# A change to a kernel

A Trainium2 kernel in Tile. Each change is traced through the code before it is run; then its result is given, and at the end why.

## The inputs

From the reference program:

~~~python
kernel_name = 'mk_xattn_seq_d1_seqx_r2_4a6faf'
~~~

The reference program's inputs, by name, type and shape:

~~~text
x: float32 [2, 2048, 512]
ctx_1024: float32 [2, 77, 512]
L0_xattn_enc_in_w: float32 [1536, 512]
L0_xattn_enc_in_b: float32 [1536]
L0_xattn_enc_out_w: float32 [512, 512]
L0_xattn_enc_out_b: float32 [512]
L0_xattn_enc_ff1_w: float32 [2048, 512]
L0_xattn_enc_ff1_b: float32 [2048]
L0_xattn_enc_ff2_w: float32 [512, 2048]
L0_xattn_enc_ff2_b: float32 [512]
L0_xattn_enc_n1_s: float32 [512]
L0_xattn_enc_n1_b: float32 [512]
L0_xattn_enc_n2_s: float32 [512]
L0_xattn_enc_n2_b: float32 [512]
L0_xattn_enc_rel: float32 [256, 16]
L0_xattn_dec_sa_in_w: float32 [1536, 512]
L0_xattn_dec_sa_in_b: float32 [1536]
L0_xattn_dec_sa_out_w: float32 [512, 512]
L0_xattn_dec_sa_out_b: float32 [512]
L0_xattn_dec_ca_in_w: float32 [1536, 512]
L0_xattn_dec_ca_in_b: float32 [1536]
L0_xattn_dec_ca_out_w: float32 [512, 512]
L0_xattn_dec_ca_out_b: float32 [512]
L0_xattn_dec_ff1_w: float32 [2048, 512]
L0_xattn_dec_ff1_b: float32 [2048]
L0_xattn_dec_ff2_w: float32 [512, 2048]
L0_xattn_dec_ff2_b: float32 [512]
L0_xattn_dec_n1_s: float32 [512]
L0_xattn_dec_n1_b: float32 [512]
L0_xattn_dec_n2_s: float32 [512]
L0_xattn_dec_n2_b: float32 [512]
L0_xattn_dec_n3_s: float32 [512]
L0_xattn_dec_n3_b: float32 [512]
L0_xattn_dec_rel_self: float32 [256, 16]
L0_xattn_dec_rel_cross: float32 [256, 16]
~~~

## The kernel

This version passes the check below. Parts that the changes do not touch are left out, as marked.

~~~python
import math
from contextlib import ExitStack
import concourse.bass as bass
import concourse.tile as tile
from concourse import mybir
from concourse.bass import ts
# ... lines 7 to 12 stand in the diff
PSUM = bass.MemoryType.PSUM
DRAM = bass.MemoryType.DRAM
P = 128
B, T, S, D = 2, 2048, 77, 512
H, HD, DFF = 16, 32, 2048
NC = D // P
NF = DFF // P
HC = P // HD
MB = 512
NMB = T // MB
TB = MB // P
EPS = 1e-6
SCALE = 1.0 / math.sqrt(HD)
NEG = -1e30
LOWEST = -3.0e38
_VECS = [
    ("enc_n1_s", D), ("enc_n1_b", D), ("enc_n2_s", D), ("enc_n2_b", D),
    ("dec_n1_s", D), ("dec_n1_b", D), ("dec_n2_s", D), ("dec_n2_b", D),
    ("dec_n3_s", D), ("dec_n3_b", D),
    ("enc_in_b", 3 * D), ("dec_sa_in_b", 3 * D), ("dec_ca_in_b", 3 * D),
    ("enc_ff1_b", DFF), ("dec_ff1_b", DFF),
]
_COL, NVEC = {}, 0
for _n, _w in _VECS:
    _COL[_n] = NVEC
    NVEC += _w // P
_ROWS = ["enc_bv", "enc_out_b", "enc_ff2_b", "sa_bv", "dec_sa_out_b", "ca_bv", "dec_ca_out_b", "dec_ff2_b"]
# ... lines 40 to 45 stand in the diff
    x, src = ins["x"], ins["ctx_1024"]
    out_rows = out.rearrange("b (m t p) d -> b m p t d", p=P, t=TB)
    x_rows = x.rearrange("b (m t p) d -> b m p t d", p=P, t=TB)
    def wchunk(name, c0, n=D):
        return ins[name][:, c0 : c0 + n].rearrange("(c p) o -> p c o", p=P)
    const = ctx.enter_context(tc.tile_pool(name="const", bufs=1))
    dram = ctx.enter_context(tc.tile_pool(name="dram", bufs=1, space=DRAM))
    ident = const.tile([P, P], F32, name="ident")
    make_identity(nc, ident)
    mhalf = const.tile([P, TB], F32, name="mhalf")
    qbias = const.tile([P, NC], F32, name="qbias")
    nc.gpsimd.memset(mhalf, -0.5)
    vecs = const.tile([P, NVEC], F32, name="vecs")
    ckT_d = dram.tile([P, NC, B * S], F32, name="ckT_d")
    cv_d = dram.tile([S, B, D], F32, name="cv_d")
    def vec(name, i):
        c = _COL[name] + i
        return vecs[:, c : c + 1]
    def row_into(t, name):
        i = _ROWS.index(name)
        nc.sync.dma_start(t, ins["rows"][i : i + 1, :].to_broadcast([P, D]))
    tz = [dram.tile([H, RB + 1, LT], F32, name=f"tz{m}", tag=f"tz{m}") for m in (0, 2)]
    tz.insert(1, None)
    tzg = [dram.tile([P + 1, LT], F32, name=f"tzg{g}", tag=f"tzg{g}") for g in range(NC)]
    def make_bias(m, rel, v):
        nc.vector.memset(v[:, m, :], 0.0)
        nc.vector.tensor_scalar(v[:, m, P : P + NREL], rel[:, m, :], rel[:, m, 0:1], None, ALU.subtract)
        nc.sync.dma_start(tz[m][:, :RB, :], v[:, m : m + 1, :].to_broadcast([H, RB, LT]))
    def self_load(rel):
        for r in range(HC):
            table = ins["rel"][1].rearrange("(g r) u -> r g u", r=HC)[r : r + 1, :, :P]
            nc.sync.dma_start(rel[r * RB : (r + 1) * RB], table.to_broadcast([RB, NC, P]))
    def self_bias(rel, v, g):
        nc.vector.tensor_scalar(v[:, g, P : 2 * P], rel[:, g, :], rel[:, g, 0:1], None, ALU.subtract)
        nc.sync.dma_start(tzg[g][:P, :], v[:, g, :])
    def bias_tile(dst, m, nq, nk, off, h0=0, step=1):
        flat = tz[m].rearrange("h b t -> h (b t)")[h0::step]
        for r0 in range(0, nq, RB):
            n = min(RB, nq - r0)
            o = off - r0
            skew = flat[:, o : o + RB * (LT - 1)].rearrange("h (b u) -> b h u", u=LT - 1)
# ... lines 87 to 104 left out
    y1 = [
        [dram.tile([P, TB, D], F32, name=f"y1_{b}_{m}", tag=f"y1_{b}_{m}") for m in range(NMB)]
# ... lines 107 to 109 left out
    with (
        tc.tile_pool(name="ac", bufs=1) as ac,
        tc.tile_pool(name="asb", bufs=1) as sb,
        tc.tile_pool(name="asm", bufs=3) as sm,
        tc.tile_pool(name="aps", bufs=1, space=PSUM) as ps,
        tc.manual_schedule(),
    ):
        kT = ac.tile([P, NC, T], F32, name="kT")
# ... lines 118 to 122 left out
        pts_all = ac.tile([P, 8, HC * P], F32, name="pts")
# ... lines 124 to 127 left out
        count = {"bank": 0, "banks": 7, "pts": 0, "oT": 0, "mm": 0}
        def bank():
            i = count["bank"] % count["banks"]
            count["bank"] += 1
            return psum[:, i, :]
        def in_turn(what, tile):
            i = count[what] % tile.shape[1]
            count[what] += 1
            return tile[:, i, :]
        def rows4(r):
            return slice(r * HD, (r + 1) * HD)
        nTs, qTs, ots, sums_of = {}, {}, {}, {}
        wbig, xs, xr = {}, {}, {}
        def small_w(c0, name="dec_sa_in_wT"):
            w = sb.tile([P, NC, P], F32, name="wqk", tag="wqk", bufs=2)
            nc.sync.dma_start(w, wchunk(name, c0, P))
            return w
        def big_w(kind, b, m):
            if wbig.get("is") != (kind, b, m):
# ... lines 147 to 152 left out
        def q_job(b, m, g):
            def run(w):
                mm = bank()
                for c in range(NC):
                    nc.tensor.matmul(mm, w[:, c, :], nTs[b, m][:, c, :], start=(c == 0), stop=(c == NC - 1))
                q = sb.tile([P, MB], F32, name="q", tag="q", bufs=3)
                nc.vector.tensor_scalar(q, mm, vec("dec_sa_in_b", g), SCALE, ALU.add, ALU.mult)
                qTs[b, m, g] = q
            return lambda: small_w(g * P), run, True
        def k_job(b, m, g):
            def run(w):
                mm = bank()
                for c in range(NC):
                    nc.tensor.matmul(mm, w[:, c, :], nTs[b, m][:, c, :], start=(c == 0), stop=(c == NC - 1))
                d, bi = kT[:, g, ts(m, MB)], vec("dec_sa_in_b", NC + g)
# ... lines 168 to 172 left out
        def v_job(b, m, t):
            def run(w):
                mm = bank()
# ... lines 176 to 181 left out
        def out_job(b, m, t):
            def run(w):
                x1 = xr.pop((b, m, t))
                mm = bank()
# ... lines 186 to 192 left out
        def residual_load(b, m, t, place=None):
            x1 = sb.tile([P, D], F32, name="xr", tag="xr", bufs=2) if place is None else place
# ... lines 195 to 202 left out
        def norm_load(b, m, t, place=None):
            x1 = sb.tile([P, D], F32, name="xt", tag="xt", bufs=2) if place is None else place
            nc.sync.dma_start(x1, x_rows[b, m, :, t, :])
            xs[b, m, t] = x1
        def norm_stats(b, m, t):
            x1 = xs[b, m, t]
            st = sm.tile([P, 6], F32, name="bnst", tag="bnst")
            mv = sm.tile([P, 2], F32, name="bnmv", tag="bnmv")
            nc.vector.bn_stats(st, x1)
            nc.vector.bn_aggr(mv, st)
            rs = sm.tile([P, 2], F32, name="rstd", tag="rstd")
# ... lines 214 to 216 left out
        def norm_center(b, m, t):
            x1, mv, rs = xs[b, m, t]
            xs[b, m, t] = x1
            engine = nc.gpsimd if (b, m) != (0, 0) else nc.vector
            engine.tensor_scalar(x1, x1, mv[:, 0:1], rs[:, 1:2], ALU.subtract, ALU.mult)
        def norm_turn(b, m, t, apart=False):
            xn = xs.pop((b, m, t))
# ... lines 224 to 226 left out
            pts = [bank()] * NC
            if apart:
                pts[0] = bank()
            for c in range(NC):
                nc.tensor.transpose(pts[c][:, ts(c, P)], xn[:, ts(c, P)], ident)
            for c in range(NC):
                d, pt = nT[:, c, ts(t, P)], pts[c]
# ... lines 234 to 238 left out
        def pieces(i):
# ... lines 240 to 244 left out
            out, k0 = [], 0
            for s in sizes:
                out.append((k0, s))
                k0 += s
            return out
        units = [(b, m, g, t) for b in range(B) for m in range(NMB) for g in range(NC) for t in range(TB)]
        stream = [(n, k0, kn) for n, u in enumerate(units) for k0, kn in pieces(u[1] * TB + u[3])]
        state = {}
        biases = {}
        def load_bias(b, m, g):
            bi = sb.tile([P, HC, 2 * P], F32, name="bias", tag="bias", bufs=2)
            flat = tzg[g].rearrange("a t -> (a t)")
            for r0 in range(0, P, RB):
                o = P - 1 - r0
                heads = flat[o : o + P * LT].rearrange("(h x) -> h x", x=RB * LT)
                skew = heads[:, : RB * (LT - 1)].rearrange("h (b u) -> b h u", u=LT - 1)
                nc.sync.dma_start(bi[r0 : r0 + RB], skew[:, :, : 2 * P])
            biases[b, m, g] = bi
        def probabilities(n):
            w = (units[n][1] + 1) * MB
            at = END - HC * w if n % 2 else 0
            return [pp[:, at + r * w : at + (r + 1) * w] for r in range(HC)]
        late_exps = []
        def exps(k):
            for _ in range(min(k, len(late_exps))):
                late_exps.pop(0)[1]()
        def scores(n, k0, kn):
            b, m, g, t = units[n]
            i = m * TB + t
# ... lines 274 to 280 stand in the diff
                if t == 0:
                    sums_of[b, m, g] = sm.tile([P, TB, HC], F32, name="sums", tag="sums")
            st = state[n]
            last = k0 + kn == i + 1
            q = qTs[b, m, g]
            banks = [bank() for _ in range(HC)]
            for r in range(HC):
                nc.tensor.matmul(
                    banks[r][:, : kn * P], q[rows4(r), ts(t, P)], kT[rows4(r), g, k0 * P : (k0 + kn) * P],
                    start=True, stop=True,
                )
            far = max(0, kn - 2) if last else kn
            col = st["col"]
            for r in range(HC):
                p, s, c = st["p"][r], banks[r], col
                if far:
                    nc.vector.tensor_scalar(
                        p[:, k0 * P : (k0 + far) * P], s[:, : far * P], 1.0, None, ALU.mult, ALU.max,
                        accum_out=st["mx"][:, r, c : c + 1],
                    )
                    c += 1
                if last:
                    w = (kn - far) * P
                    nc.vector.tensor_tensor_reduce(
                        p[:, (i + 1) * P - w : (i + 1) * P], s[:, far * P : kn * P],
                        biases[b, m, g][:, r, 2 * P - w :], 1.0, LOWEST, ALU.add, ALU.max,
                        accum_out=st["mx"][:, r, c : c + 1],
                    )
                    c += 1
            st["col"] = c
            if not last:
                return
            nc.vector.tensor_reduce(st["nm"], st["mx"][:, :, :c], AX.X, ALU.max, negate=True)
            for r in range(HC):
                p, nm, to = st["p"][r][:, : (i + 1) * P], st["nm"][:, r : r + 1], sums_of[b, m, g][:, t, r : r + 1]
                def run(p=p, nm=nm, to=to):
                    nc.scalar.activation(p, p, AF.Exp, bias=nm, accum_out=to)
                if m:
# ... lines 319 to 326 stand in the diff
                ks = range(k0, k0 + kn)
                if first:
                    loads += [[(n, k, r) for k in ks] for r in range(HC)]
                else:
                    loads += [[(n, k, r) for r in range(HC)] for k in ks]
            for o, load in enumerate(loads):
                pt = bank()
                pts = in_turn("pts", pts_all).rearrange("p (x q) -> p x q", q=P)
                for x, (n, k, r) in enumerate(load):
# ... lines 336 to 342 stand in the diff
                if o == min(3, len(loads) - 1):
                    exps(1)
            exps(1)
        def values(n, k0, kn):
            b, m, g, t = units[n]
            i = m * TB + t
            for k in range(k0, k0 + kn):
                ot = psum[:, 7, :].rearrange("p (t q) -> p t q", q=P)
                for r in range(HC):
                    nc.tensor.matmul(
                        ot[rows4(r), t, :], vv[:, k, ts(g * HC + r, HD)], got.pop((n, k, r)),
                        start=(k == 0), stop=(k == i),
                    )
# ... lines 356 to 369 stand in the diff
                nc.sync.dma_start(d[:, :, a, :].rearrange("r t q -> t r q"), rt[ts(a, RB), :])
            yield
            rb = sm.tile([P, TB, HC, HD], F32, name="rirows", tag="rirows", bufs=1).rearrange("p t r d -> p (t r d)")
            rows = d[:, :TB].rearrange("r t a q -> r (t a q)")
            for r in range(HC):
                nc.sync.dma_start(rb[rows4(r), :], rows[r : r + 1, :].to_broadcast([HD, MB]))
            yield
# ... lines 377 to 383 stand in the diff
            yield
            rb = bank()
            flat = rows.rearrange("p t r d -> p (t r d)")
            for t in range(TB):
                nc.tensor.transpose(rb[:, ts(t, P)], flat[:, ts(t, P)], ident)
            nc.vector.tensor_tensor(ots[b, m, g], rb, ots[b, m, g], ALU.mult)
            yield
        def encoder():
            NS = B * S
            at = [HC * MB * 2]
            def area(width, parts=P, n=None):
                o = at[0] if n is None else n
                if n is None:
                    at[0] += width
                return pp[:parts, o : o + width]
            def chunks(a):
                return a.rearrange("p (c n) -> p c n", c=NC)
            nTa = chunks(area(NC * NS))
            o0 = at[0]
            qTa, kTa, oTa = chunks(area(NC * NS)), chunks(area(NC * NS)), chunks(area(NC * NS))
            vva = area(B * D, S).rearrange("p (b d) -> p b d", b=B)
            eba = area(H * S, S).rearrange("p (h k) -> p h k", h=H)
            pra = [area(H * S, S), area(H * S, S, 2 * HC * MB - 2048)]
            row = area(D, S)
# ... lines 408 to 417 left out
            def load_row(name):
                i = _ROWS.index(name)
                nc.sync.dma_start(row, ins["rows"][i : i + 1, :].to_broadcast([S, D]))
# ... lines 421 to 424 left out
            def stats():
                for b in range(B):
                    st = sm.tile([P, 6], F32, name="bnst", tag="bnst")
                    mv = sm.tile([P, 2], F32, name="emv", tag="emv", bufs=2)
                    nc.vector.bn_stats(st[:S], e[:, b, :])
                    nc.vector.bn_aggr(mv[:S], st[:S])
                    rs = sm.tile([P, 2], F32, name="ers", tag="ers", bufs=2)
# ... lines 432 to 434 left out
            def center(b):
                mv, rs = keep.pop(("norm", b))
                xn = pra[0][:, ts(b, D)]
                nc.vector.tensor_scalar(xn, e[:, b, :], mv[:S, 0:1], rs[:S, 1:2], ALU.subtract, ALU.mult)
                return xn
            def turned(b, xn, n=None):
                pt = bank()
                for c in range(NC):
                    nc.tensor.transpose(pt[:, ts(c, P)][:, :S], xn[:, ts(c, P)], ident[:S, :S])
# ... lines 444 to 446 left out
                        nc.vector.tensor_copy(d, s)
                    else:
                        nc.vector.tensor_scalar(d, s, vec(f"enc_{n}_s", c), vec(f"enc_{n}_b", c), ALU.mult, ALU.add)
            def project(w, done, f0=0):
                for o in range(NC):
                    mm = bank()
                    for c in range(NC):
                        nc.tensor.matmul(
                            mm[:, :NS], w[:, c, ts(o, P)], nTa[:, c, :], start=(c == 0), stop=(c == NC - 1)
                        )
                    done(f0 + o, mm[:, :NS])
            def rows_of(xT, f0, b, w, add, dst):
                mm = bank()
                for c in range(NC):
                    nc.tensor.matmul(
                        mm[:S, :], xT[:, f0 + c, ts(b, S)], w[:, c, :], start=(c == 0), stop=(c == NC - 1)
                    )
                nc.vector.tensor_tensor(dst, mm[:S, :], add, ALU.add)
            def score(b):
                banks = [bank() for _ in range(HC)]
                for g in range(NC):
                    for r in range(HC):
                        nc.tensor.matmul(
                            banks[r][:S, ts(g, S)], qTa[rows4(r), g, ts(b, S)], kTa[rows4(r), g, ts(b, S)],
# ... lines 471 to 477 stand in the diff
                    nc.vector.tensor_tensor(pr[:, r], s, by_r[:, r], ALU.add)
                nc.vector.tensor_reduce(mx[:S], pr, AX.X, ALU.max)
                nc.gpsimd.tensor_tensor(
                    pr, pr, mx[:S, :, :, None].to_broadcast([S, HC, NC, S]), ALU.subtract
                )
            def exp(b):
# ... lines 484 to 490 stand in the diff
            def turn_p(b):
                pr = pra[b].rearrange("p (r g k) -> p r g k", r=HC, g=NC)
                for g in range(NC):
                    pt = bank()
                    for r in range(HC):
                        nc.tensor.transpose(pt[:S, ts(r, S)], pr[:, r, g, :], ident[:S, :S])
                    nc.vector.tensor_copy(ptsa[:, ts(g, HC * S)], pt[:S, : HC * S])
            def times_v(b):
                ot = bank()
                for g in range(NC):
                    for r in range(HC):
                        h = g * HC + r
                        nc.tensor.matmul(
                            ot[rows4(r), ts(g, S)], vva[:, b, ts(h, HD)], ptsa[:, h * S : (h + 1) * S],
                            start=True, stop=True,
                        )
                nc.vector.tensor_copy(oTa[:, :, ts(b, S)], ot[:, : NC * S].rearrange("p (g k) -> p g k", k=S))
            def relu(f, mm):
                nc.vector.tensor_scalar(hTa[:, f, :], mm, vec("enc_ff1_b", f), 0.0, ALU.add, ALU.max)
            def add_row():
                for b in range(B):
                    nc.gpsimd.tensor_tensor(e[:, b, :], e[:, b, :], row, ALU.add)
            nc.sync.dma_start(e, src.rearrange("b s d -> s b d"))
            def stage():
# ... lines 515 to 521 left out
            yield lambda: [turned(b, keep.pop(b), "n1") for b in range(B)]
# ... lines 523 to 570 left out
            yield lambda: [turned(b, keep.pop(b), "n2") for b in range(B)]
            def first(i):
# ... lines 573 to 577 left out
            for i in range(NC):
                yield lambda i=i: first(i)
            def second(i):
                for o in range(NC):
                    mm = bank()[:, :NS]
# ... lines 583 to 591 left out
            yield lambda: [turned(b, e[:, b, :]) for b in range(B)]
# ... lines 593 to 601 left out
        def norm_stages(y, n, row, place, done):
            keep = {}
            def stats():
                st = sm.tile([P, 6], F32, name="bnst", tag="bnst")
                mv = sm.tile([P, 2], F32, name="cmv", tag="cmv", bufs=4)
                rs = sm.tile([P, 3], F32, name="crs", tag="crs", bufs=4)
# ... lines 608 to 619 left out
            def turned():
                xn, pt, dst = keep["xn"], bank(), done()
                for c in range(NC):
                    nc.tensor.transpose(pt[:, ts(c, P)], xn[:, ts(c, P)], ident)
# ... lines 624 to 626 left out
            return stats, center, turned, add
        def q_group(o, w, nT, dst):
            mm = bank()
# ... lines 630 to 632 left out
        def attend_stages(q, kTc, v, y, biased, pr, pts, place, w_o, bi=None):
# ... lines 634 to 636 left out
            def score():
                mx = sm.tile([P, NC, HC], F32, name="cmx", tag="cmx", bufs=3)
                banks = [bank() for _ in range(HC)]
                for g in range(NC):
                    for r in range(HC):
                        nc.tensor.matmul(
                            banks[r][:, ts(g, S)], q(g)[rows4(r)], kTc[rows4(r), g, :], start=True, stop=True
                        )
                for r in range(HC):
                    s = banks[r][:, : NC * S].rearrange("p (g k) -> p g k", k=S)
# ... lines 647 to 650 left out
                    nc.vector.tensor_reduce(mx[:, :, r], s, AX.X, ALU.max)
                    nc.vector.tensor_tensor(d, s, mx[:, :, r, None].to_broadcast([P, NC, S]), ALU.subtract)
            def exp():
                nc.scalar.activation(pr, pr, AF.Exp)
            def sums():
                su = sm.tile([P, H], F32, name="csu", tag="csu", bufs=2)
                ri = sm.tile([P, H], F32, name="cri", tag="cri", bufs=2)
                nc.vector.tensor_reduce(su, prh, AX.X, ALU.add)
                nc.vector.reciprocal(ri, su)
                keep["ri"] = ri
            def normalize():
                ri = keep["ri"]
                nc.gpsimd.tensor_tensor(prh, prh, ri[:, :, None].to_broadcast([P, H, S]), ALU.mult)
            def turned():
                for g in range(NC):
                    pt = bank()
                    for r in range(HC):
                        nc.tensor.transpose(pt[:S, ts(r, P)], prh[:, g * HC + r, :], ident)
                    nc.scalar.copy(pts(g), pt[:S, :])
            def times_v():
                ot = bank()
                for g in range(NC):
                    for r in range(HC):
                        h = g * HC + r
                        nc.tensor.matmul(
                            ot[rows4(r), ts(g, P)], v[:, ts(h, HD)], pts(g)[:, ts(r, P)], start=True, stop=True
                        )
                keep["oT"], keep["bank"] = place(), ot
                nc.scalar.copy(keep["oT"], ot)
            def out():
                mm, oT = bank(), keep["oT"]
# ... lines 682 to 684 left out
            return score, exp, sums, normalize, turned, times_v, out, keep
        def first_cross():
# ... lines 687 to 692 left out
            prs = [pp[:, o + 4096 + i * H * S : o + 4096 + (i + 1) * H * S] for i in range(2)]
            o += 4096 + 2 * H * S
# ... lines 695 to 700 left out
            rows = {"dec_ca_out_b": kT[:, 0, 3 * MB :], "dec_ff2_b": kT[:, 3, 3 * MB :]}
            oT, xn = kT[:, 1, 3 * MB :], kT[:, 2, 3 * MB :]
            def pts(g):
                return kT[:S, g, 2 * MB : 3 * MB]
            def loads():
                for t in range(TB):
                    nc.sync.dma_start(ys[t], y1[0][0][:, t, :])
                for n, row in rows.items():
                    i = _ROWS.index(n)
                    nc.sync.dma_start(row, ins["rows"][i : i + 1, :].to_broadcast([P, D]))
# ... lines 711 to 717 left out
            at(0, loads)
            at(5, more_loads)
            for t in range(TB):
                y = lambda t=t: ys[t]
                fs = norm_stages(
                    y, "n2", rows["dec_ca_out_b"], lambda: xn, lambda t=t: nT[:, :, ts(t, P)]
# ... lines 724 to 728 left out
            for t in range(TB):
                y = lambda t=t: ys[t]
                fs = attend_stages(
                    lambda g, t=t: qT[:, g, ts(t, P)], kTc, vc, y, t < 2, prs[t % 2], pts, lambda: oT, wo
# ... lines 733 to 735 left out
                fs = norm_stages(y, "n3", rows["dec_ff2_b"], lambda: xn, lambda: slab)
# ... lines 737 to 743 left out
        blocks = [(b, m) for b in range(B) for m in range(NMB)]
        NU = NC * TB
        jobs = {n: [] for n in range(-1, len(units) + NU)}
        light = {n: [] for n in range(-1, len(units) + NU)}
        ahead = {n: [] for n in range(-1, len(units) + NU)}
        late = {n: [] for n in light}
        for x, (b, m) in enumerate(blocks):
            u = x * NU
            first = m == 0
            jobs[max(u - 5, -1)].append(q_job(b, m, 0))
            jobs[max(u - 4, -1)].append(k_job(b, m, 0))
            jobs[(u + 1 if first else u - 3 + (x == 1)) if x else -1].append(v_job(b, m, 0))
            jobs[(u + 2 if first else u - 2 + (x == 1)) if x else 1].append(v_job(b, m, 1))
            jobs[u + 3 if first else u + 1].append(v_job(b, m, 2))
            jobs[u + 4 if first else u + 2].append(v_job(b, m, 3))
# ... lines 759 to 763 left out
            for t in range(TB):
                end = x == len(blocks) - 1
                jobs[u + NU + (2 if end else 7) + t].append(out_job(b, m, t))
                if not end:
                    light[u + NU + 6 + t].append(lambda b=b, m=m, t=t: residual(b, m, t))
                elif t < 2:
                    light[u + NU - 1].append(lambda b=b, m=m, t=t: residual(b, m, t))
                if x:
                    light[u - NU + 5 + t].append(lambda b=b, m=m, t=t: norm_load(b, m, t))
                    ahead[u - NU + 6 + t].append(lambda b=b, m=m, t=t: norm_stats(b, m, t))
                    ahead[u - NU + 6 + t].append(lambda b=b, m=m, t=t: norm_center(b, m, t))
                    light[u - NU + 7 + t].append(lambda b=b, m=m, t=t: norm_turn(b, m, t))
            for g in range(NC):
                apart = not (x == len(blocks) - 1 and g >= NC - 2)
                d = spread(b, m, g) if apart else divide(b, m, g)
                for k in range(4 if apart else 2):
                    light[u + g * TB + TB + k].append(lambda d=d: next(d, None))
                at = u + g * TB - 3
                light[max(at, -1)].append(lambda b=b, m=m, g=g: load_bias(b, m, g))
        for t in range(TB):
            norm_load(0, 0, t, {2: pp[:, :D], 3: pp[:, 10624 : 10624 + D]}.get(t))
            if t == 0:
                nc.sync.dma_start(vecs, ins["vecs"])
        relg = kT[:, 1, MB : 2 * MB].rearrange("p (g u) -> p g u", u=P)
        vg = kT[:, 0, MB:].rearrange("p (g u) -> p g u", u=LT)
# ... lines 789 to 791 left out
        def load_next():
            while len(loaded) < min(len(queue), ran[0] + (5 if ran[0] < 4 else 3)):
# ... lines 794 to 799 left out
        v = pp[:H, 13056 : 13056 + 3 * LT].rearrange("h (m u) -> h m u", u=LT)
        nc.gpsimd.memset(vg[:, :, :P], 0.0)
        nc.gpsimd.memset(vg[:, :, 2 * P :], NEG)
        rel = pp[:H, 12288 : 12288 + 3 * NREL].rearrange("h (m u) -> h m u", u=NREL)
        nc.sync.dma_start(rel, ins["rel"].rearrange("m h u -> h m u"))
        def warm(k):
            idle = bank()
            for _ in range(k):
                nc.tensor.transpose(idle[:, :P], ident, ident)
        idle = bank()
        for _ in range(11):
            nc.tensor.matmul(idle[:, :P], ident, ident, start=True, stop=True)
        for t in range(TB + 2):
            if t < TB:
                norm_stats(0, 0, t)
            if 1 <= t <= TB:
                norm_center(0, 0, t - 1)
            if t == 2:
                self_bias(relg, vg, 0)
                load_next()
                row_into(bv, "sa_bv")
            if t >= 2:
                norm_turn(0, 0, t - 2, apart=True)
                warm(6)
        for n, stage in enumerate(encoder()):
            if n == 13:
                light[n + 1].append(stage)
            else:
                late[n + (n >= 10)].append(stage)
# ... lines 829 to 834 stand in the diff
                f()
            for _, run, _ in jobs[n]:
                load_next()
                run(loaded[ran[0]])
                ran[0] += 1
            for f in late[n]:
                f()
            if n == 5:
                load_next()
        for r, fs in first_cross().items():
            light[len(units) // 2 + 1 + r] += fs
        hT = kT.rearrange("p c (f n) -> p (c f) n", n=MB)
        vflat = vv.rearrange("p a d -> p (a d)")
        low, high = pp[:, : END // 2], pp[:, END // 2 :]
        nT2 = high[:, : NC * MB].rearrange("p (c n) -> p c n", n=MB)
        oflat = oT_all.rearrange("p a q -> p (a q)")
        prs = [oflat[:, : H * S], pts_all[:, 5:8, :].rearrange("p a k -> p (a k)")[:, : H * S]]
        kTc = pts_all[:, 4, : NC * S].rearrange("p (c k) -> p c k", k=S)
        n2_sums, o_sums, vc, qT = [high[:, (4 + k) * D : (5 + k) * D] for k in range(4)], [], [], []
        def big(i):
            return vflat[:, i * TB * D : (i + 1) * TB * D]
        ys = [big(i).rearrange("p (t d) -> p t d", t=TB) for i in (0, 1, 3)]
        def y_of(x, t):
            return ys[x % 3][:, t, :]
# ... lines 859 to 862 left out
        def early_loads():
            nc.sync.dma_start(nTt, nT3_d)
            row_into(bv, "dec_ca_out_b")
            for o in range(2):
                o_sums.append(sb.tile([P, NC, P], F32, name="wqk", tag="wqk", bufs=2).rearrange("p c o -> p (c o)"))
        def last_loads():
            t = sb.tile([P, MB], F32, name="q", tag="q", bufs=3)
            nc.sync.dma_start(t[:S, :], cv_d[:, 0, :])
            vc.append(t)
            xt_ring.append(sb.tile([P, MB], F32, name="q", tag="q", bufs=3))
        def late_loads():
# ... lines 874 to 877 left out
            for _ in range(2):
                t = sb.tile([P, HC, 2 * P], F32, name="bias", tag="bias", bufs=2)
                qT.append(t.rearrange("p (g a) k -> p g (a k)", g=2))
        xt_ring = []
        light[len(units) - 5].append(early_loads)
        light[len(units) - 1].append(last_loads)
        TOK = MB // 2
# ... lines 885 to 891 left out
        ones = {
            (0, 4): vflat[:, 12 * D :].rearrange("p (k z o) -> p k z o", k=4, z=4),
            (4, 7): kT[:, :, 3 * MB : 3 * MB + 3 * P].rearrange("p k (z o) -> p k z o", z=3),
# ... lines 895 to 897 left out
        def minus(engine, out, a, b):
            engine.tensor_tensor(out, a, b, ALU.subtract)
# ... lines 900 to 927 left out
        def w1_sums(n):
            raw = free[:, : 4 * D].rearrange("p (r k o) -> p r k o", r=2, k=NC)
            got = free[:, 4 * D :].rearrange("p (s k o) -> p s k o", s=4, k=2)
# ... lines 931 to 933 left out
            s1, s2, s3, s4 = (got[:, s] for s in range(4))
# ... lines 935 to 944 left out
        def wc_sums(name, turned):
            z = free.rearrange("p (z k o) -> p z k o", z=8, k=2)
            q = {}
            for i, (r, c) in enumerate(((0, 0), (0, 1), (1, 0), (1, 1))):
                nc.sync.dma_start(z[:, i], quarter(name, c, r) if turned else quarter(name, r, c))
                q[r, c] = z[:, i]
            s1, s2, s3, s4 = (z[:, 4 + i] for i in range(4))
            if turned:
# ... lines 953 to 965 left out
        for u, name, turned, dst in (
            (2 * NU, "dec_ca_in_wT", True, wq_d), (6 * NU, "dec_ca_out_wT", False, wo_d)
        ):
            light[u + 7].append(lambda name=name, turned=turned: wc_sums(name, turned))
            late[u + 8].append(lambda dst=dst: wc_store(dst))
        u = 2 * NU
        for c, k in enumerate((0, 2, 4, 10)):
            light[u + k + 2].append(lambda c=c: w2_store(c, 1))
            late[u + k + 1].append(lambda c=c: w2_store(c, 0))
        for c, k in enumerate((0, 2, 4, 10)):
            light[u + k].append(lambda c=c: w2_sums(c))
        u = 6 * NU
        for n, k in enumerate((0, 2, 4, 10)):
            light[u + k].append(lambda n=n: w1_sums(n))
            late[u + k + 1].append(lambda n=n: w1_store(n))
        ONE = (
# ... lines 982 to 989 left out
        TWO = (
# ... lines 991 to 999 left out
        per = len(first_slots) + 4 * len(TWO)
# ... lines 1001 to 1009 left out
        def cross_tiles(n):
            for j in Q_SLOTS.get(n, ()):
# ... lines 1012 to 1015 left out
            for j in O_SLOTS.get(n, ()):
# ... lines 1017 to 1032 left out
        tiles, fed, used = weight_tiles(), [0], [0]
        def feed(upto):
            while fed[0] < upto:
                src = next(tiles, None)
                if src is None:
                    return
                dst = w_ring[fed[0] % len(w_ring)]
                fed[0] += 1
                if len(src.shape) == 3:
                    dst = dst.rearrange("p (c o) -> p c o", c=2)
                nc.sync.dma_start(dst, src)
# ... lines 1044 to 1059 left out
        mixed = oflat[:, H * S : H * S + 12 * P].rearrange("p (k n) -> p k n", n=P)
# ... lines 1061 to 1107 left out
        def first_product(n):
# ... lines 1109 to 1111 left out
            name, by, chain, fresh, to = ONE[j]
            a, b = next_w(2), of_n(by)
            mm = psum[:, chains[0][chain][f0 % 2], :]
            for f in range(2):
                for c in range(2):
                    nc.tensor.matmul(
                        mm[:, ts(f, TOK)], a[:, c, ts(f, P)], b[:, c, :],
                        start=fresh and f == 0 and c == 0, stop=c == 1, skip_group_check=True,
                    )
            got = mm.rearrange("p (f n) -> p f n", f=2)
            f = (int(to[0]) - 1) * (NF // 2) + 2 * f0
            dst = hT[:, f : f + 2, ts(int(to[1]) - 1, TOK)]
            if to == "21":
                src = got
            elif to not in [p[4] for p in ONE[:j]]:
                nc.scalar.copy(dst, got)
                return
            else:
                ve.tensor_tensor(dst, dst, got, ALU.add)
# ... lines 1131 to 1133 left out
        after = {}
        def second_product(x, j, part):
            if j == 0 and part == 0:
                chains[0] = start_turn()
            name, by, chain, fresh, to = TWO[j]
            i1, i2 = chains[0][chain]
            for k in range(2 * part, min(2 * part + 2, 7)):
                bank_i, col = ((i1, 0), (i1, 1), (i1, 2), (i2, 1), (i2, 2), (i2, 0), (i2, 3))[k]
                lhs, w = lefts[j][k], next_w(4)
                for c in range(4):
                    nc.tensor.matmul(
                        psum[:, bank_i, ts(col, P)], lhs[:, c, :], w[:, c, :],
                        start=fresh and k in (0, 3) and c == 0, stop=c == 3, skip_group_check=True,
                    )
            one = psum[:, i1, :].rearrange("p (k n) -> p k n", n=P)
            two = psum[:, i2, :].rearrange("p (k n) -> p k n", n=P)
            c0 = 4 * (j % 2)
            if part == 1:
                nc.scalar.copy(mixed[:, 11], one[:, 0])
                ve.tensor_tensor(
                    mixed[:, c0 : 9 : 8 - c0], one[:, 1:3], mixed[:, 11:12].to_broadcast([P, 2, P]), ALU.add
# ... lines 1155 to 1157 left out
            ve.tensor_tensor(mixed[:, 9:11], two[:, 1:3], mixed[:, 8:9].to_broadcast([P, 2, P]), ALU.add)
# ... lines 1159 to 1173 left out
        def ff_slot(s):
            rows_later.pop(s, lambda: None)()
# ... lines 1176 to 1185 left out
            feed(used[0] + len(w_ring))
            after.pop(s, lambda: None)()
# ... lines 1188 to 1193 left out
        def cross(x):
            b, m = blocks[x]
            plan = [[] for _ in range(per)]
            def place(tag):
                if tag == "xr":
                    return lambda: sb.tile([P, D], F32, name=tag, tag=tag, bufs=2)
# ... lines 1200 to 1212 left out
            def q_product(j):
                if j == 0:
                    held["q"] = bank(), bank()
                name, by, chain, fresh, to = ONE[j]
                a, n, mm = next_w(2), of_n2(by), held["q"][chain]
                for f in range(2):
                    for c in range(2):
                        nc.tensor.matmul(
                            mm[:, ts(f, TOK)], a[:, c, ts(f, P)], n[:, c, :],
                            start=fresh and f == 0 and c == 0, stop=c == 1, skip_group_check=True,
                        )
                r, c = int(to[0]) - 1, int(to[1]) - 1
                got, dst = mm.rearrange("p (f n) -> p f n", f=2), qT[r][:, :, ts(c, TOK)]
                if to in [p[4] for p in ONE[:j]]:
                    nc.vector.scalar_tensor_tensor(dst, got, SCALE, dst, ALU.mult, ALU.add)
                else:
                    for f in range(2):
                        nc.scalar.activation(
                            dst[:, f, :], got[:, f, :], AF.Identity, bias=qbias[:, 2 * r + f : 2 * r + f + 1], scale=SCALE
# ... lines 1232 to 1240 left out
            def sums_o(t):
                s = {n: of_o(t, n) for n in ("S1", "S2", "S3", "S4", "11", "12", "21")}
                a21, a22 = (held["o", t + 1]["bank"][:, ts(c, TOK)] for c in range(2))
# ... lines 1244 to 1247 left out
            def o_product(t, j):
                if j == 0:
                    held["out"] = bank(), bank()
                name, by, chain, fresh, to = ONE[j]
                a, mm = of_o(t, name), held["out"][chain][:, :TOK]
                if by[0] == "T":
                    w = next_w(2)
                else:
                    r, c = int(by[0]) - 1, int(by[1]) - 1
                    w = wbt[:, 2 * r : 2 * r + 2, ts(c, TOK)]
                for c in range(2):
                    nc.tensor.matmul(
                        mm, a[:, ts(c, P)], w[:, c, :], start=fresh and c == 0, stop=c == 1, skip_group_check=True
# ... lines 1261 to 1278 left out
            for t in range(TB):
# ... lines 1280 to 1282 left out
                fs = attend_stages(
                    lambda g, t=t: qT[g // 2][:, g % 2, ts(t, P)], kTc, vc[0][:S, :], y, biased, prs[t % 2],
                    lambda g: pts_all[:S, g, :], place("xr"), wbt,
# ... lines 1286 to 1292 left out
                fs = norm_stages(y, "n3", bo, place("xt"), lambda t=t: nTt[:, :, ts(t, P)])
                at = (35, 36, 44, 45)[t]
                for k, f in zip((0, 2, 4), fs):
                    plan[at + k].append(f)
                rows_later[x * per + 15 + t] = fs[3]
            for fs in plan:
                for f in fs:
                    f()
                yield
        slot(-1)
        load_next()
        end = len(units)
        size = [m * TB + t + 1 for b, m, g, t in units]
        turned_to, scored_to, at = {n: 0 for n in range(end)}, {}, [0]
        def may_score():
            if at[0] == len(stream):
                return False
            n, k0, kn = stream[at[0]]
            same = n >= 2 and units[n][:2] == units[n - 2][:2]
            return n < 2 or turned_to[n - 2] >= (min(k0 + kn, size[n - 2]) if same else size[n - 2])
        def score_next():
            n, k0, kn = stream[at[0]]
            scores(n, k0, kn)
            scored_to[n] = k0 + kn
            at[0] += 1
# ... lines 1318 to 1350 stand in the diff
        late_loads()
        count.update(bank=0, banks=4)
        side = cross(1)
        slot(end)
        for s in range(4):
            ff_slot(s)
        for t in (2, 3):
            residual_add(*blocks[-1], t)
        slot(end + 1)
        for s in range(4, 8):
            next(side)
            ff_slot(s)
        for n in range(end + 2, end + 6):
            next(side)
            slot(n)
        nc.sync.dma_start(wbt, wchunk("dec_ca_out_wT", 0))
        row_into(bo, "dec_ff2_b")
        for t in range(TB):
            new_y(0, t)
        for x in range(len(blocks)):
            if x:
                side = cross(x + 1) if x + 1 < len(blocks) else iter(())
            for n in range(per):
                if x or n >= 8:
                    next(side, None)
                    ff_slot(x * per + n)
def _laid_out(inputs):
# ... lines 1378 to 1383 left out
    arrays["vecs"] = np.concatenate([g[n].reshape(-1, P).T for n, _ in _VECS], axis=1)
    values = {"enc_bv": g["enc_in_b"][2 * D :], "sa_bv": g["dec_sa_in_b"][2 * D :], "ca_bv": g["dec_ca_in_b"][2 * D :]}
    arrays["rows"] = np.stack([values[n] if n in values else g[n] for n in _ROWS])
# ... lines 1387 to 1405 left out
~~~

## The check

Each version is built for the chip and then run in the instruction-level simulator with its race detector on. The run must end, and the outputs must be finite and agree with the reference within bounds. A version can fail by a data race, a semaphore race, a deadlock, NaN or inf, wrong values, a read of memory that it has not written, or a refusal by the build. The simulator fills memory that was never written with NaN and refuses most reads of bytes that still belong to an earlier tile. Tile gives a tile its slot at its first write; tiles of one tag take their slots in the order in which the code first writes them, while other ready work may be reordered; a deadlock over slots is found when the kernel is built.

## Change 1, to the kernel above

~~~diff
--- before.py
+++ after.py
@@ -7,6 +7,7 @@
 from concourse.masks import make_identity
 from concourse._compat import with_exitstack
 F32 = mybir.dt.float32
+BF16 = mybir.dt.bfloat16
 AF = mybir.ActivationFunctionType
 ALU = mybir.AluOpType
 AX = mybir.AxisListType
@@ -40,6 +41,7 @@
 LT = 384
 RB = 32
 NREL = 2 * P - 1
+NPC = 5
 @with_exitstack
 def tile_encoder_decoder(ctx: ExitStack, tc: tile.TileContext, ins, out):
     nc = tc.nc
@@ -274,7 +276,7 @@
             if k0 == 0:
                 state[n] = {
                     "p": probabilities(n),
-                    "mx": sm.tile([P, HC, 8], F32, name="mx", tag="mx"),
+                    "mx": sm.tile([P, HC, NPC], F32, name="mx", tag="mx"),
                     "nm": sm.tile([P, HC], F32, name="nm", tag="nm"),
                     "col": 0,
                 }
@@ -319,8 +321,57 @@
                     late_exps.append((n, run))
                 else:
                     run()
+            if m:
+                split_max(n)
+        max_rows = {}
+        unspread = []
+        def split_max(n):
+            parts, nm = parts_of[n % 2], state[n]["nm"]
+            by = parts[:, : 3 * HC].rearrange("p (r x) -> p x r", x=3)
+            engine = nc.vector if units[n][1] == 2 else nc.gpsimd
+            left = sm.tile([P, HC], F32, name="left", tag="left", bufs=2)
+            engine.tensor_copy(by[:, 0], nm)
+            engine.tensor_tensor(left, nm, by[:, 0], ALU.subtract)
+            engine.tensor_copy(by[:, 1], left)
+            engine.tensor_tensor(by[:, 2], left, by[:, 1], ALU.subtract)
+            unspread.append(n)
+        def turn_max(upto):
+            while unspread and unspread[0] <= upto:
+                n = unspread.pop(0)
+                max_rows[n] = sm.tile([P, 1, RB], BF16, name="mt", tag="mt", bufs=3)
+                nc.vector.transpose(max_rows[n][:, 0], parts_of[n % 2])
+        def far(n, k0, kn):
+            return units[n][1] > 0 and k0 + kn < units[n][1] * TB + units[n][3]
+        def far_turn(n, k0, kn):
+            b, m, g, t = units[n]
+            q, rows = qTs[b, m, g], max_rows[n]
+            banks = [bank() for _ in range(HC)]
+            by_k = [bk[:, : kn * P].rearrange("p (k a q) -> p k a q", k=kn, a=HC) for bk in banks]
+            for turned in range(HC):
+                for a in range(HC):
+                    r = (a + turned) % HC
+                    nc.tensor.matmul(
+                        by_k[r][:, :, a, :], chosen[rows4(a), r : r + 1].to_broadcast([RB, P]),
+                        rows[rows4(a)].to_broadcast([RB, kn, RB]),
+                        start=turned == 0, stop=False, skip_group_check=True,
+                    )
+            for k in range(kn):
+                for r in range(HC):
+                    nc.tensor.matmul(
+                        banks[r][:, ts(k, P)], kT[rows4(r), g, ts(k0 + k, P)], q[rows4(r), ts(t, P)],
+                        start=False, stop=k == kn - 1, skip_group_check=True,
+                    )
+            for r in range(HC):
+                pts = in_turn("pts", pts_all)
+                nc.scalar.activation(pts[:, : kn * P], banks[r][:, : kn * P], AF.Exp)
+                for k in range(kn):
+                    got[n, k0 + k, r] = pts[:, ts(k, P)]
+            exps(1)
         got = {}
         def turn(pieces):
+            if far(*pieces[0]):
+                far_turn(*pieces[0])
+                return
             first = units[pieces[0][0]][1] == 0
             loads = []
             for n, k0, kn in pieces:
@@ -336,7 +387,7 @@
                     nc.tensor.transpose(pt[:, ts(x, P)], state[n]["p"][r][:, ts(k, P)], ident)
                     got[n, k, r] = pts[:, x, :]
                 w = len(load) * P
-                if o % 2 if first else o >= (len(loads) + 1) // 2:
+                if o % 2 or units[n][1] == NMB - 1:
                     nc.vector.tensor_copy(pts[:, : len(load), :], pt[:, :w])
                 else:
                     nc.scalar.copy(pts[:, : len(load), :], pt[:, :w])
@@ -356,14 +407,22 @@
                 if t == TB - 1 and k == i:
                     o = ots[b, m, g] = in_turn("oT", oT_all)
                     (nc.vector.tensor_copy if m else nc.scalar.copy)(o, psum[:, 7, :])
-        ri_of = [const.tile([P, RB], F32, name=f"ri{i}") for i in range(2)]
+        ri_of = [const.tile([P, RB], F32, name=f"ri{i}") for i in range(1)]
         for t in ri_of:
             nc.vector.memset(t, 1.0)
+        parts_of = [const.tile([P, RB], BF16, name=f"parts{i}") for i in range(2)]
+        chosen = const.tile([P, HC], BF16, name="chosen")
+        for t in parts_of:
+            nc.gpsimd.memset(t, 1.0)
+        def choose():
+            by = ident.rearrange("p (a j) -> p j a", a=HC)
+            for r in range(HC):
+                nc.vector.tensor_reduce(chosen[:, r : r + 1], by[:, 3 * r : 3 * r + 3, :], AX.XY, ALU.max)
         rec_d = [dram.tile([HC, 2 * TB, HC, RB], F32, name=f"rec{i}", tag=f"rec{i}") for i in range(2)]
         def spread(b, m, g):
-            ri, d = ri_of[g % 2], rec_d[g % 2]
+            ri, d = ri_of[0], rec_d[g % 2]
             nc.vector.reciprocal(ri[:, : TB * HC], sums_of[b, m, g].rearrange("p t r -> p (t r)"))
-            rt = sm.tile([P, RB], F32, name="rt", tag="rt", bufs=2)
+            rt = sm.tile([P, RB], F32, name="rt", tag="rt", bufs=1)
             nc.vector.transpose(rt, ri)
             yield
             for a in range(P // RB):
@@ -377,7 +436,7 @@
             nc.gpsimd.tensor_tensor(ots[b, m, g], rb, ots[b, m, g], ALU.mult)
             yield
         def divide(b, m, g):
-            ri = sm.tile([P, TB, HC], F32, name="ri", tag="ri", bufs=2)
+            ri = sm.tile([P, TB, HC], F32, name="ri", tag="ri", bufs=1)
             nc.vector.reciprocal(ri, sums_of[b, m, g])
             rows = sm.tile([P, TB, HC, HD], F32, name="rirows", tag="rirows", bufs=1)
             nc.vector.tensor_copy(rows, ri[:, :, :, None].to_broadcast([P, TB, HC, HD]))
@@ -471,7 +530,7 @@
                             start=True, stop=True,
                         )
                 pr = pra[b].rearrange("p (r g k) -> p r g k", r=HC, g=NC)
-                mx = sm.tile([P, HC, NC], F32, name="emx", tag="emx", bufs=2)
+                mx = sm.tile([P, HC, NC], F32, name="cmx", tag="cmx", bufs=3)
                 by_r = eba.rearrange("p (g r) k -> p r g k", r=HC)
                 for r in range(HC):
                     s = banks[r][:S, : NC * S].rearrange("p (g k) -> p g k", k=S)
@@ -484,7 +543,7 @@
                 nc.scalar.activation(pra[b], pra[b], AF.Exp)
             def normalize(b):
                 pr = pra[b].rearrange("p (h k) -> p h k", k=S)
-                su = sm.tile([P, H], F32, name="esu", tag="esu", bufs=2)
+                su = sm.tile([P, H], F32, name="csu", tag="csu", bufs=2)
                 nc.vector.tensor_reduce(su[:S], pr, AX.X, ALU.add)
                 nc.vector.reciprocal(su[:S], su[:S])
                 nc.gpsimd.tensor_tensor(pr, pr, su[:S, :, None].to_broadcast([S, H, S]), ALU.mult)
@@ -829,6 +888,7 @@
         light[-1].append(lambda: row_into(bo, "dec_sa_out_b"))
         light[0].append(lambda: [self_bias(relg, vg, g) for g in range(1, NC)])
         light[1].append(lambda: make_bias(0, rel, v))
+        light[8].append(choose)
         light[6].append(lambda: make_bias(2, rel, v))
         def slot(n):
             for f in light[n]:
@@ -1318,33 +1378,36 @@
         score_next()
         score_next()
         slot(0)
-        i = 0
-        while i < len(stream):
-            n = stream[i][0]
-            pair = [p for p in stream[i : i + 2] if p[0] == n]
+        before = None
+        for n, k0, kn in stream:
+            m = units[n][1]
             while scored_to.get(n) != size[n]:
                 score_next()
-            while any(u == n for u, _ in late_exps):
-                exps(1)
-            ends = pair[-1][1] + pair[-1][2] == size[n]
+            ends = k0 + kn == size[n]
             if ends:
+                while any(u == n for u, _ in late_exps):
+                    exps(1)
                 for f in ahead[n + 1]:
                     f()
-            turn(pair)
+            turn_max(n)
+            turn([(n, k0, kn)])
             if n == end - 2:
-                for _, k0, _ in pair:
-                    feed(k0 + 4)
-            turned_to[n] = pair[-1][1] + pair[-1][2]
+                feed(k0 + 4)
+            turn_max(n + 1)
+            turned_to[n] = k0 + kn
+            if before:
+                values(*before)
             if ends and n + 1 < end:
                 slot(n + 1)
             if may_score():
                 score_next()
-            exps(2 if units[n][1] == 1 else 1)
-            for p in pair:
-                values(*p)
-            while may_score() and (len(pair) > 1 or units[n][1] == 0):
+            exps({1: 2, 2: 1}.get(m, 0))
+            if not m:
+                values(n, k0, kn)
+            before = (n, k0, kn) if m else None
+            while may_score():
                 score_next()
-            i += len(pair)
+        values(*before)
         xt_ring += [sb.tile([P, D], F32, name="xt", tag="xt", bufs=2) for _ in range(2)]
         for t in (2, 3):
             residual_load(*blocks[-1], t, pts_all[:, 2 * t - 3, :])
~~~

### Trace

1. The hunks in order.
- `BF16` and `NPC = 5` are added; `mx` shrinks to `[P, HC, 5]`.
- New `split_max`, `turn_max`, `far`, `far_turn`: tags `left`, `mt`, tiles `parts_of`, `chosen`, four `bank()` banks, four `pts` slots.
- The engine choice of the `pts` copy changes.
- `ri_of` drops to one tile; `rt` and `ri` go to `bufs=1`; `choose` is added.
- Encoder tiles move to tags `cmx`, `csu`.
- `light[8]` gains `choose`.
- The main loop takes one piece per trip, moves the `late_exps` drain under `ends`, and defers `values` by a trip for m > 0.

2. Does `mx` overflow 5 columns? `col` grows by 1 per piece, and by 2 on the last piece when its local `far` is non-zero. A piece fills at most one bank, `kn * P` ≤ 512, so kn ≤ 4. Unit i = 15 has 16 blocks: four pieces give 3 + 2 = 5 columns. The sizes in `pieces` are left out. The name `far` in `scores` is assigned there, so it stays a local and does not meet the new function.

3. Does the split carry the max? `by[:, x]` addresses column 3r + x of `parts`, columns 0 to 11. The three bf16 terms sum to `nm` up to about 24 bits. Columns 12 to 31 hold the memset 1.0, so the transpose reads only written bytes. `nm`, `left` and `parts` lie in SBUF, which GpSimd may use, and each partition is read where it was written.

4. Does the seed land correctly? The vector transpose works in 32×32 blocks: `rows[32a + j, q'] = parts[32a + q', j]`. `by[p, j, a] = ident[p, 32a + j]`, so `chosen[p, r]` is 1 when p mod 32 lies in 3r..3r+2. The matmul gives, on every partition, the sum over j of `chosen[32a+j, r] * rows[32a+j, q']`, which is `nm[32a+q', r]`, at column k·128 + 32a + q'. That is query 32a+q', the layout of `kT.T @ q`. The score then adds on top, and Exp gives the transposed probability.

5. Written bits in `far_turn`. At `turned == 0`, r = a, so each bank gets one `start=True` covering all 128 partitions. The Trainium skill, PSUM — Partial Sum Buffer, states that this clears the bits of the whole bank and that a matmul without it overwrites where the bit is clear. Turns 1 to 3 overwrite the other column groups, and the `kT` matmuls add on set bits. The arithmetic closes.

6. Do two row tiles write one bank? Bank 0 by hand:
- turned 0: a = 0, r = 0, operands on partitions 0–31, instruction 1.
- turned 1: a = 3, r = 0, partitions 96–127, instruction 8.
- turned 2: a = 2, partitions 64–95, instruction 11.
- turned 3: a = 1, partitions 32–63, instruction 14.
- then `kT[rows4(0)]`, partitions 0–31, instruction 17.

So one bank and all its quadrants take writes from row tiles 0, 3, 2, 1, 0. Bank 1 gets instruction 14's neighbour at turned 3, a = 2 (instruction 15), then row tile 1 at instruction 18. The same PSUM page states that different row tiles may not access one bank at once, that software must synchronise them, and that such a pair raises a collision. The Trainium skill, TensorE: Matmul & The Clock Gate, says matmuls of different row groups run concurrently, starting about 4 ns apart; they start and end in order but overlap. Tile gives two TensorE instructions queue order only, which is not enough across row tiles. No line in `far_turn` puts a wait between these matmuls; the rotation `(a + turned) % HC` only spaces them three instructions apart. By contrast `scores` keeps `banks[r]` to `rows4(r)`, and `values` uses column tiles with 128-row operands. This is an unordered PSUM bank conflict, first met at the first far piece of unit 16 (m = 1, i = 4, five blocks, so its first piece ends at 4 or below; `k0 + kn < 4` depends on the unseen sizes, but units 17 onward with i ≥ 5 have such a piece).

7. Operand legality. `rows[rows4(a)]` is `[32, 1, 32]` broadcast to `[32, kn, 32]` with step 0; the stationary operand has column step 0; the output is a strided 3-D view inside one bank. Both operands are bf16 and start on the same partition 32a. The tensor page allows a column step from -1,023 to 1,024, which includes 0. The bf16 output of `tensor_reduce` in `choose` could meet a low-precision check of the builder; the op is max, which accumulates nothing, and the Trainium skill does not say more.

8. Are `chosen` and `max_rows[n]` written first? `choose` runs in `slot(8)`, before unit 16. `split_max(n)` runs at the last `scores` piece of n, forced by `while scored_to.get(n) != size[n]`, and `turn_max(n)` precedes `turn`. Could `split_max(n + 2)` overwrite `parts_of[n % 2]` early? `may_score` lets n+2 finish only after pieces of n are turned, hence after `turn_max(n)`. With `mt` at 3 slots and only n and n+1 live, no slot cycle forms.

9. Deferred exps. A piece that is neither far nor last would have `k0 + kn == i`, and would transpose `p` before the drain. That needs a last piece of one block; for m > 0 the last piece likely holds at least 2, but the sizes in `pieces` are left out. The remaining `exps` calls read raw `p` that far pieces no longer use. `scores(n + 2)` writing `p` columns once `turned_to[n]` advances, while exps of n are still pending? Unit n, first piece far: `turned_to[n] = 4`, then `score_next` may issue n+1's pieces and afterwards n+2's first piece into the same `pp` region. For m = 3 the exps issued by then are one per `far_turn`, plus those spent during unit n−1. n+1 has about four pieces; after trip 1 `while may_score()` runs all of them and then (n+2, 0, 4) if n+1 was not already complete. Exps of n pending at that point would read n+2's scores and give wrong sums. The count turns on the unseen sizes: n finishes scoring during n−1's last trips, with few `exps` calls between. This is a possible later fault in values.

10. `pts` ring: 8 slots, 4 per trip. Trip j writes four, `values(before)` reads the other four before trip j+1 reuses them. A near piece takes kn ≤ 4 slots. It closes. `ri`, `rt` at one slot are written and read within `spread`'s first stage. The `cmx`, `csu` shapes match their other users.

11. Weighing. The bank conflict of step 6 stands in every far piece on every schedule and is met as soon as m = 1 is turned, before any output is compared. Step 9's hazard would show only at the end. A build refusal from step 7 would come earlier but rests on no printed line. The forecast is a data race in PSUM.

Verdict before the run: it fails with a data race (chance of passing: 27 in 100).

### Result

The version failed with a data race.

~~~text
PsumBankConflict: PSUM bank conflict (core 0): PE WRITE(psum_109) and the earlier PE WRITE(psum_109) both use PSUM bank 2, partitions 0-31, and nothing orders them: the earlier instruction is PE instruction #695 and engine PE is only synchronized with PE instructions through #688. PSUM collision: two Tensor Engine matmuls from different row tiles (stationary operands at SBUF partitions 32 and 0, tiling mode 32x128) write the same PSUM bank quadrant (partitions 0-127 and 0-127) without ordering. The PE array runs different row tiles of one tiling mode concurrently; on trn2 this is NRT error 1004 (PSUM_COLLISION) at 4 or more fp32 columns per matmul and silently wrong sums at 1-2 columns.
Prior Instruction I-1491 :  PE Matmult wait:S[DVE_49]>=278 out=[dt.float32@psum_109_set+1056:[[4096, 128], [128, 3], [1, 32]]] in=[dt.bfloat16@mt_1434_set+1024:[[32, 32], [0, 3], [1, 32]], dt.bfloat16@chosen_114_set+129:[[4, 32], [0, 128]]] start_tensor_calc=True stop_tensor_calc=False tile_size=(32, 128) tile_position=(32, 0) ldweights=False 
Current Instruction I-1494 :  PE Matmult out=[dt.float32@psum_109_set+1024:[[4096, 128], [128, 3], [1, 32]]] in=[dt.bfloat16@mt_1434_set:[[32, 32], [0, 3], [1, 32]], dt.bfloat16@chosen_114_set+1:[[4, 32], [0, 128]]] start_tensor_calc=False stop_tensor_calc=False tile_size=(32, 128) tile_position=(0, 0) ldweights=False 
~~~

## Trying a fix

Step 6 found this fault. The message's I-1491, at row tile 32, and I-1494, at row tile 0, are `far_turn` seeds for `a = 1` and `a = 0` writing bank 2. Each seed must span all 128 rows, with `chosen` zero outside block `a`.

~~~diff
--- before.py
+++ after.py
@@ -352,6 +352,6 @@
                     r = (a + turned) % HC
                     nc.tensor.matmul(
-                        by_k[r][:, :, a, :], chosen[rows4(a), r : r + 1].to_broadcast([RB, P]),
-                        rows[rows4(a)].to_broadcast([RB, kn, RB]),
+                        by_k[r][:, :, a, :], chosen[:, r, a : a + 1].to_broadcast([P, P]),
+                        rows[:].to_broadcast([P, kn, RB]),
                         start=turned == 0, stop=False, skip_group_check=True,
                     )
@@ -412,11 +412,11 @@
             nc.vector.memset(t, 1.0)
         parts_of = [const.tile([P, RB], BF16, name=f"parts{i}") for i in range(2)]
-        chosen = const.tile([P, HC], BF16, name="chosen")
+        chosen = const.tile([P, HC, HC], BF16, name="chosen")
         for t in parts_of:
             nc.gpsimd.memset(t, 1.0)
         def choose():
-            by = ident.rearrange("p (a j) -> p j a", a=HC)
+            by = ident.rearrange("p (a j) -> p a j", a=HC)
             for r in range(HC):
-                nc.vector.tensor_reduce(chosen[:, r : r + 1], by[:, 3 * r : 3 * r + 3, :], AX.XY, ALU.max)
+                nc.vector.tensor_reduce(chosen[:, r, :], by[:, :, 3 * r : 3 * r + 3], AX.X, ALU.max)
         rec_d = [dram.tile([HC, 2 * TB, HC, RB], F32, name=f"rec{i}", tag=f"rec{i}") for i in range(2)]
         def spread(b, m, g):
~~~

Every seed now uses the full array, and only row tile r follows in bank r. The zero rows of `chosen` multiply finite, written values, so each sum is unchanged. `chosen` grows from 8 to 32 bytes per partition, probably within its padding. The message names row tiles of one tiling mode; the step from full rows to 32 rows should be ordered. Step 9's deferred exps remain the main risk, though the counts for four pieces close. A pass is likelier than not. Chance of passing: 76 in 100.

The patched version passed the check.

The run confirms that the message is gone and the outputs meet the bounds; the patched version was not run on a chip. It cures the fault: four seeds of a bank share one full-row tile. "Each seed must span all 128 rows" is too strong, since keeping bank r to `rows4(r)`, as `scores` does, also separates them. It gives up the overlap of seeds from different row groups. That full-row and 32-row writes are ordered rests on the check.

## Why change 1 failed

The rule stands in the message and in the Trainium skill, PSUM — Partial Sum Buffer: matmuls of different row tiles of one tiling mode run concurrently and may not write one bank × quadrant unless software orders them. Queue order is not enough. Before the change, the matmuls of one `scores` call were safe among themselves because `banks[r]` only took `rows4(r)`.

A chip would be harmed: each seed writes 3 × 32 = 96 columns, above the 4 at which both sources give error 1004 (not run).

The trace in hindsight. Step 6 decided it. It walked bank 0 (matmuls 1, 8, 11, 14, 17); the reported pair is `banks[1]`, matmuls 2 and 5. "Only spaces them three instructions apart" is the minimum: one gap per bank is 7.

Step 7: "allows a column step from -1,023" is the Fast Weight Load condition, not a legality rule; the build accepted step 0.

Step 10: "read within `spread`'s first stage" is false for `rt`, which the DMAs read after the first `yield`, and the `ri` tile set to `bufs=1` belongs to `divide`, not to `spread`. "A near piece takes kn ≤ 4 slots" holds only for m > 0: at m = 0 `turn` builds one load per r, so four slots whatever kn.

Steps 2, 6 and 9 rested on the left-out sizes; the message shows kn = 3, likely unit 16. The patched version keeps step 9's lines unchanged and met the bounds. Step 9's "n finishes scoring during n−1's last trips" is false: once the last piece of n−2 is turned, `may_score` holds for every piece of n and `while may_score()` scores them in that same trip, so the `exps` calls of all of n−1's trips come between.

To carry over. When a change adds 32-row matmuls into PSUM, list for each bank the start partition and the row count of the operands of every matmul that writes it. Two different row tiles of one tiling mode on one bank × quadrant need a wait or an explicit drain between them; spacing them in the queue is neither.
